# A change to a kernel

A Trainium2 kernel in raw Bass. Each change is traced through the code before it is run; then its result is given, and at the end why.

## The inputs

The reference program's inputs, by name, type and shape:

~~~text
x: float32 [625, 1024]
src: int32 [10000]
dst: int32 [10000]
L0_gnn_W: float32 [1024, 1024]
L0_gnn_b: float32 [1024]
L0_ffn_lin0_w: float32 [1024, 1024]
L0_ffn_lin0_b: float32 [1024]
L0_ffn_swi1_w1: float32 [1024, 1024]
L0_ffn_swi1_b1: float32 [1024]
L0_ffn_swi1_w2: float32 [1024, 1024]
L0_ffn_swi1_b2: float32 [1024]
L0_ffn_gate_w: float32 [8, 1024]
L0_ffn_exp_w1: float32 [8, 1024, 1024]
L0_ffn_exp_w3: float32 [8, 1024, 1024]
L0_ffn_exp_w2: float32 [8, 1024, 1024]
L0_ffn_sh_w1: float32 [1024, 2048]
L0_ffn_sh_w3: float32 [1024, 2048]
L0_ffn_sh_w2: float32 [2048, 1024]
L0_ffn_lin1_w: float32 [1024, 1024]
L0_ffn_lin1_b: float32 [1024]
L0_ffn_swi2_w1: float32 [1024, 1024]
L0_ffn_swi2_b1: float32 [1024]
L0_ffn_swi2_w2: float32 [1024, 1024]
L0_ffn_swi2_b2: float32 [1024]
~~~

## The kernel

This version passes the check below. Parts that the changes do not touch are left out, as marked.

~~~python
import concourse.bass as bass
from concourse import mybir
from contextlib import ExitStack
T = 625
D = 1024
EDGES = 10000
EXPERTS = 8
TOP = 4
P = 128
KC = D // P
TT = 125
NT = T // TT
HT = 314
# ... lines 14 to 38 left out
def build(nc, x, src, dst, gnn_b, biases, gate, stream, out):
# ... lines 40 to 51 left out
    x1_dram = nc.dram_tensor("x1_dram", (T, D), f32).ap()
    ctx = ExitStack()
    with ctx:
        def sb(name, shape, dt):
            return ctx.enter_context(nc.sbuf_tensor(name, shape, dt))
        def sem(name):
            return ctx.enter_context(nc.semaphore(name))
# ... lines 59 to 61 left out
        rows = sb("rows", [P, NT, D], f32)
# ... lines 63 to 105 left out
        acc = ctx.enter_context(nc.psum_tensor("acc", [P, 8, 512], f32))
# ... lines 107 to 166 left out
        HK = KC // 2
# ... lines 168 to 177 left out
        p1, u2 = [yr[:, (HK + n) * HT:(HK + n + 1) * HT] for n in range(2)]
# ... lines 179 to 182 left out
        def quads_until(q, t):
            return quad_place(q, t) + 1
        def lows_until(q, t):
            return DVE_QUADS.index(t) + 1 if q == 0 else len(DVE_QUADS) + NQ * (q - 1) + t + 1
        class Seven:
            def __init__(self, n, lin, swi, gated, b_lin, b_gate, b_up, pairs):
                self.n, self.lin, self.swi, self.gated = n, lin, swi, gated
                self.b_lin, self.b_gate, self.b_up, self.pairs = b_lin, b_gate, b_up, pairs
                self.xs, self.sums, self.quads = n * KC, n * HK, n * NQ * KC
                self.splits, self.quad_sums = n * (HK + 1), n * 4 * KC
                self.pool_lows, self.dve_lows = n * len(POOL_QUADS), n * (len(DVE_QUADS) + NQ * (KC - 1))
                self.p1, self.u, self.c = n * KC, n * 3 * KC, n * (3 * KC + 1)
# ... lines 195 to 197 left out
            def raw_free(self, eng, q):
                last_raw = max(RAW_QUADS, key=lambda t: quad_place(q, t))
                eng.wait_ge(quad_hi, self.quads + quads_until(q, last_raw))
# ... lines 201 to 215 left out
        def ysum(m):
            return rows[:, :, :].rearrange("p i d -> p (i d)")[:, m * TP:(m + 1) * TP]
# ... lines 218 to 220 left out
        unit_done = sem("unit_done")
        const_ready = sem("const_ready")
        tri_set = sem("tri_set")
        dst_loaded = sem("dst_loaded")
        src_loaded = sem("src_loaded")
        x_loaded = [sem(f"x_loaded{i}") for i in range(NT)]
        small_loaded = sem("small_loaded")
        onehot_ready = sem("onehot_ready")
        onehot_used = sem("onehot_used")
        upper_ready = sem("upper_ready")
        high_copied = sem("high_copied")
        counts_read = sem("counts_read")
        banks_read = sem("banks_read")
        counts_hi = sem("counts_hi")
        counts_lo = sem("counts_lo")
        deg_done = sem("deg_done")
        deg_root = sem("deg_root")
        dis_ready = sem("dis_ready")
        act_chain = sem("act_chain")
        squares_ready = sem("squares_ready")
        shift_ready = sem("shift_ready")
        root_ready = sem("root_ready")
        xn_ready = sem("xn_ready")
        xt_done = sem("xt_done")
        xt_hi = sem("xt_hi")
        xt_lo = sem("xt_lo")
        x_again = sem("x_again")
        gnn_copy = sem("gnn_copy")
        gnn_tp = sem("gnn_tp")
        gnn_half = sem("gnn_half")
        gnn_hi = sem("gnn_hi")
        gnn_lo = sem("gnn_lo")
        agg_done = sem("agg_done")
        gnn_x1 = sem("gnn_x1")
        ln_var = sem("ln_var")
        ln_root = sem("ln_root")
        ln_rows = sem("ln_rows")
        ln_tp = sem("ln_tp")
        ln_hi = sem("ln_hi")
        ln_lo = sem("ln_lo")
        pads_zero = sem("pads_zero")
        x1_saved = sem("x1_saved")
        x1_back = sem("x1_back")
# ... lines 264 to 269 stand in the diff
                if gates:
                    self.silu = sem(name + "_silu")
                    self.prod = sem(name + "_prod")
                if parts:
                    self.hi = sem(name + "_hi")
                    self.lo = sem(name + "_lo")
        swi1 = Stage("swi1", U_SWI1)
        sha = Stage("sha", U_SHA)
        exp = Stage("exp", U_EXP)
        shb = Stage("shb", U_SHB)
        xs_lo = sem("xs_lo")
        swi2 = Stage("swi2", U_SWI2, parts=False)
        TWO = (Seven(0, U_LIN0, U_SWI1, swi1, B_LIN0, B_S1A, B_S1B, LIN0_PAIRS),
               Seven(1, U_LIN1, U_SWI2, swi2, B_LIN1, B_S2A, B_S2B, (0, 1) * HK))
        sha_y = sem("sha_y")
        shb_sum = sem("shb_sum")
        shb_dhi = sem("shb_dhi")
        shb_dlo = sem("shb_dlo")
        h_tp = sem("h_tp")
        h_copied = sem("h_copied")
        h_saved = sem("h_saved")
        gate_split = sem("gate_split")
        gate_loaded = sem("gate_loaded")
        logits_summed = sem("logits_summed")
        logits_copied = sem("logits_copied")
        logits_done = sem("logits_done")
        shifted = sem("shifted")
        exped = sem("exped")
        mask_ready = sem("mask_ready")
        slots_done = sem("slots_done")
        routed = sem("routed")
        order_ready = sem("order_ready")
        oh_ready = sem("oh_ready")
        tok_done = sem("tok_done")
        tok_copied = sem("tok_copied")
        gathered = sem("gathered")
        now_ready = sem("now_ready")
        gather_go = sem("gather_go")
        save_go = sem("save_go")
        xe_tp = sem("xe_tp")
        xe_hi = sem("xe_hi")
        xe_lo = sem("xe_lo")
        yt_copied = sem("yt_copied")
# ... lines 313 to 320 left out
        o_rows = sem("o_rows")
        xs_ready = sem("xs_ready")
        t_sum = sem("t_sum")
# ... lines 324 to 329 left out
        quad_done = sem("quad_done")
        p1_saved = sem("p1_saved")
        u_done = sem("u_done")
# ... lines 333 to 370 left out
        SPREAD = TT // 16 * 16
        LAST_STORES = ((7, 3, NT, 7), (8, 0, 2, 3), (9, 0, 3, 7), (10, 2, NT, 3))
        x1_tiles = x1_dram.rearrange("(i p) d -> p i d", p=TT)
        out_tiles = out.rearrange("(i p) d -> p i d", p=TT)
        def load_x(eng, i):
            for r0, r1 in ((0, SPREAD), (SPREAD, TT)):
                eng.dma_start(rows[r0:r1, i, :], x[i * TT + r0:i * TT + r1, :]).then_inc(x_loaded[i], 16)
        @block.sync
        def _(sp):
# ... lines 380 to 395 left out
            def load_seven(L):
# ... lines 397 to 400 left out
                for p in range(HK):
                    for s, u in enumerate((2 * p, 2 * (p + HK), 2 * p + 1, 2 * (p + HK) + 1)):
# ... lines 403 to 405 left out
                        elif s % 2 == 0:
# ... lines 407 to 410 left out
            load_seven(TWO[0])
            for s in range(RING):
                if s % 2 == 0:
                    TWO[0].raw_free(sp, KC - 2 + s // 2)
# ... lines 415 to 424 left out
            load_seven(TWO[1])
            for count, i0, i1, m in LAST_STORES:
                sp.wait_ge(o_rows, count)
                sp.dma_start(out_tiles[SPREAD:TT, i0:i1, m * P:(m + 1) * P],
                             rows[SPREAD:TT, i0:i1, m * P:(m + 1) * P]).then_inc(out_saved, 16)
        def arrived(eng, u, off):
            s = off % RING
            if isinstance(u, int):
                eng.wait_ge(raw_loaded[s], 16 * ((u + off) // RING + 1))
                if U_SHA <= u + off < U_SHA + RING:
                    eng.wait_ge(quad_done, NQ * KC - 6 + 2 * (u + off - U_SHA))
                elif u + off >= RING:
# ... lines 437 to 444 left out
        def split_lo(u, off, count=1):
# ... lines 446 to 450 left out
            for c0 in (0, D // 2):
                c = slice(c0, c0 + D // 2)
# ... lines 453 to 456 left out
        def _(pool):
# ... lines 458 to 492 left out
            def quad_lows(L):
                L.loaded(pool, 0)
                for t in POOL_QUADS:
                    n = quad_place(0, t)
                    pool.wait_ge(quad_hi, L.quads + n + 1)
# ... lines 498 to 501 left out
            quad_lows(TWO[0])
            def gather(e):
# ... lines 504 to 507 left out
                for n, (c0, cn) in enumerate(SLOT_TILES):
# ... lines 509 to 516 left out
            def save_y(e):
                pool.wait_ge(y_copied, e * KC + KC)
                pool.sem_inc(save_go, 1)
                for n, (c0, cn) in enumerate(SLOT_TILES):
                    pool.dma_start(y_dram[bass.ds(e * CAP + c0, cn), :],
                                   yrow[0:cn, n, :]).then_inc(y_saved, 16)
            pool.wait_ge(xe_tp, KC)
            gather(1)
            with pool.Fori(1, EXPERTS - 1) as e:
                save_y(e - 1)
                pool.wait_ge(xe_tp, e * KC + KC)
                gather(e + 1)
            save_y(EXPERTS - 2)
            save_y(EXPERTS - 1)
            with pool.If(fullest(pool) > CAP):
                pool.wait_ge(y_saved, 16 * 3 * EXPERTS)
                pool.wait_ge(xe_tp, EXPERTS * KC)
                pool.iota(ov_iota, [[1, OV_ALL]], base=CAP, channel_multiplier=0,
                          allow_small_or_imprecise_dtypes=True).then_inc(ov_ready, 1)
                with pool.Fori(0, OV_ROUNDS) as c:
                    with pool.Fori(0, EXPERTS) as e:
                        n = c * EXPERTS + e
                        pool.wait_ge(ov_tok_copied, n + 1)
                        pool.sem_inc(ov_go, 1)
                        pool.indirect_dma_start(out=ov_in, out_offset=None, in_=h_rows_dram,
                                                in_offset=bass.IndirectOffsetOnAxis(ap=now_tok[:, 0:1], axis=0)
                                                ).then_inc(ov_gathered, 16)
                        pool.wait_ge(ov_y, n * KC + KC)
                        pool.sem_inc(ov_go, 1)
                        pool.dma_start(ov_dram[bass.ds(e * OV_ALL + c * OV_SLOTS, OV_SLOTS), :],
                                       ov_out).then_inc(ov_saved, 16)
                        pool.wait_ge(ov_saved, n * 16 + 16)
                        pool.sem_inc(ov_go, 1)
                pool.wait_ge(ov_routed, 1)
                for n in range(NT * TOP):
                    i, k = divmod(n, TOP)
                    if n >= 1:
                        pool.wait_ge(ov_used, n)
                    pool.indirect_dma_start(out=ov_in[0:TT, :], out_offset=None, in_=ov_dram,
                                            in_offset=bass.IndirectOffsetOnAxis(ap=ov_idx[0:TT, k, i:i + 1], axis=0)
                                            ).then_inc(ov_back, 16)
                pool.wait_ge(ov_added, 2 * NT)
            pool.wait_ge(y_saved, 16 * 3 * EXPERTS)
            pool.wait_ge(xe_tp, EXPERTS * KC)
            for i in range(NT):
                for k in range(TOP):
                    if i >= 1:
                        pool.wait_ge(back_used, TOP * (i - 1) + k + 1)
                    pool.indirect_dma_start(out=back_slot(k), out_offset=None, in_=y_dram,
                                            in_offset=bass.IndirectOffsetOnAxis(
# ... lines 567 to 572 stand in the diff
            act.activation(rstd[0:TT, 0:1], ones[0:TT, 0:1], ACT.Sqrt)
            act.wait_ge(src_loaded, 16)
            act.activation(src_f[0:TT, :], idx_i[0:TT, EC:2 * EC], ACT.Copy).then_inc(act_chain, 1)
            def squares(i):
                act.wait_ge(act_chain, i + 2)
                return act.activation(h_hi[0:TT, i, :], rows[0:TT, i, :], ACT.Square, bias=sums[0:TT, 0, i:i + 1],
                                      accum_out=sums[0:TT, 1, i:i + 1])
            for i in range(NT):
                act.wait_ge(x_loaded[i], 32)
                act.activation(h_lo[0:TT, i, :], rows[0:TT, i, :], ACT.Copy, scale=-1.0 / D,
                               accum_out=sums[0:TT, 0, i:i + 1]).then_inc(act_chain, 1)
                if i >= 1:
                    squares(i - 1)
            squares(NT - 1).then_inc(squares_ready, 1)
            split_hi(0, 0)
            act.wait_ge(shift_ready, 1)
            act.activation(rstd[0:TT, :], mv[0:TT, :, 1], ACT.Sqrt).then_inc(root_ready, 1)
            act.wait_ge(shift_ready, 2)
            def normalise(i):
                act.activation(rows[0:TT, i, :], rows[0:TT, i, :], ACT.Identity, scale=rstd[0:TT, i:i + 1],
                               bias=sums[0:TT, 2, i:i + 1]).then_inc(xn_ready, 1)
            def xt_high(i):
                for q in range(2):
                    n = 2 * i + q
                    act.wait_ge(xt_done, n + 1)
                    act.activation(a_hi[:, 4 * q:4 * q + 4, i * TT:(i + 1) * TT],
                                   acc[:, XB[n], 0:4 * TT].rearrange("p (k t) -> p k t", k=4),
                                   ACT.Copy).then_inc(xt_hi, 1)
            normalise(0)
            for i in range(1, NT):
                normalise(i)
                xt_high(i - 1)
            xt_high(NT - 1)
            split_hi(0, 1)
            split_hi(0, 2)
            act.dma_start(rows[0:TT, :, :], x.rearrange("(i p) d -> p i d", p=TT)).then_inc(x_again, 16)
            act.wait_ge(small_loaded, 32)
            def h_high(m):
                act.wait_ge(gnn_tp, 2 * m + 1)
                o = slice(m * P, (m + 1) * P)
                act.activation(h_hi[0:TT, 0:4, o], acc[0:TT, 5, :].rearrange("p (i d) -> p i d", d=P),
                               ACT.Copy).then_inc(gnn_hi, 1)
            def h_high_last(m):
# ... lines 616 to 666 left out
            def save_x1(i):
                act.dma_start(x1_dram[i * TT:(i + 1) * TT, :], rows[0:TT, i, :]).then_inc(x1_saved, 16)
# ... lines 669 to 698 left out
            def quad_high(L, q, t):
                n = quad_place(q, t)
                if n >= 8:
                    act.wait_ge(quad_done, L.quads + n - 7)
# ... lines 703 to 709 left out
            def t_highs(L, kk):
                act.wait_ge(t_sum, L.sums + kk + 1)
# ... lines 712 to 740 left out
            def quads(L, after_first, after_highs, after_all):
                for q in range(KC):
                    p, w = divmod(q, 2)
                    is_gate = w == 0
                    more = q + 1 < KC
                    if more:
                        quad_high(L, q + 1, 0)
                    act.wait_ge(quad_done, L.quads + quads_until(q, 0))
                    if q >= 1:
                        act.wait_ge(c_done, L.c + 3 * q - 1)
                    act.activation(p1, acc[:, 0, 0:HT], ACT.Copy).then_inc(p1_saved, 1)
                    after_first(q)
                    if more:
                        for t in (1, 2, 3):
                            quad_high(L, q + 1, t)
                    after_highs(q)
                    if is_gate:
                        if p >= 1:
                            act.wait_ge(L.gated.prod, 4 * p)
                        gate_quad(L, C22, 1, p + HK, 3 * q + 1)
                        gate_quad(L, C11, 0 if q else 4, p, 3 * q + 2)
                    if more and q >= 1:
                        for t in (4, 5, 6):
                            quad_high(L, q + 1, t)
                    after_all(q)
                    if is_gate:
                        gate_quad(L, C21, 3, p + HK, 3 * q + 3)
                        gate_quad(L, C12, 2 if q else 5, p, 3 * q + 3)
                    if q == 0:
                        for t in (4, 5, 6):
                            quad_high(L, 1, t)
            def out_high(p, side):
                m = p + HK * (1 - side)
                act.wait_ge(swi1.prod, 4 * p + 3 + side)
                if p == HK - 1:
                    act.wait_ge(quad_done, quads_until(KC - 1, 5))
                act.activation(a_hi[:, m, 0:HT + HL], prod[:, 1 - side, 0:HT + HL], ACT.Copy).then_inc(swi1.hi, 1)
            def h_rows(p, side):
                m = p + HK * (1 - side)
                act.wait_ge(h_tp, 2 * p + side + 1)
                act.activation(rows[0:TT, 0:4, m * P:(m + 1) * P],
                               acc[0:TT, TPB, :].rearrange("p (i d) -> p i d", d=P), ACT.Copy)
                act.activation(rows[0:TT, 4, m * P:(m + 1) * P], acc[0:TT, TPB + 1, 0:P],
# ... lines 784 to 802 left out
            linear_high(TWO[0])
            quads(TWO[0], pair_high, far_rows, near_rows)
# ... lines 805 to 807 left out
            act.dma_start(h_rows_dram.rearrange("(i p) d -> p i d", p=TT), rows[0:TT, :, :]).then_inc(h_saved, 16)
# ... lines 809 to 816 left out
            for m in range(KC):
# ... lines 818 to 821 left out
                act.activation(halves(ysum(m)), acc_dense(m % 2), ACT.Copy).then_inc(sha_y, 1)
# ... lines 823 to 834 left out
                for m in range(KC):
                    split_hi(base, UNITS_UP + m + 3)
                    act.wait_ge(unit_done, base + (UNITS_UP + m + 1))
                    if m >= 2:
                        act.wait_ge(y_tp, e * KC + (m - 1))
                    act.activation(prod[:, m % 2, 0:CAP], acc[:, m % 4, 0:CAP], ACT.Copy).then_inc(yt_copied, 1)
                    if nxt:
                        expert_in_hi(e + 1, m)
            with act.Fori(0, EXPERTS - 1) as e:
                expert(e, True)
            expert(EXPERTS - 1, False)
            with act.If(fullest(act) > CAP):
                act.wait_ge(y_tp, EXPERTS * KC)
                with act.Fori(0, OV_ROUNDS) as c:
                    with act.Fori(0, EXPERTS) as e:
                        n = c * EXPERTS + e
                        own = act.value_load(order_i[0:1, bass.ds(e, 1)], min_val=0, max_val=EXPERTS - 1)
                        def load_unit(j, count):
                            act.dma_start(ov_raw, stream[bass.ds(own * UNITS_EXPERT + U_EXP + j, 1), :, :]
                                          .rearrange("u p n -> (u p) n")).then_inc(ov_loaded, 16)
                            act.wait_ge(ov_loaded, count * 16 + 16)
                            act.activation(w_hi[:, OVS, :], ov_raw, ACT.Copy).then_inc(ov_hi, 1)
                            act.wait_ge(ov_unit, count + 1)
                        act.wait_ge(ov_xt, n + 1)
                        for q in range(2):
                            act.activation(e_hi[:, 4 * q:4 * q + 4, 0:OV_SLOTS],
                                           acc[:, TPB + 1 + q, :].rearrange("p (k t) -> p k t", k=4),
                                           ACT.Copy).then_inc(ov_xhi, 1)
                        with act.Fori(0, KC) as m:
                            load_unit(m * 2, n * UNITS_EXPERT + m * 2)
                            load_unit(m * 2 + 1, n * UNITS_EXPERT + m * 2 + 1)
                            act.activation(silu[:, 0:OV_SLOTS], acc[:, 2, 0:OV_SLOTS], ACT.Silu).then_inc(ov_silu, 1)
                            act.wait_ge(ov_prod, n * KC + m + 1)
                            act.activation(g_hi[:, bass.ds(m, 1), 0:OV_SLOTS].rearrange("p m t -> p (m t)"),
                                           prod[:, 0, 0:OV_SLOTS], ACT.Copy).then_inc(ov_ghi, 1)
                        with act.Fori(0, KC) as m:
                            load_unit(m + UNITS_UP, n * UNITS_EXPERT + m + UNITS_UP)
                            act.activation(prod[:, 1, 0:OV_SLOTS], acc[:, 2, 0:OV_SLOTS], ACT.Copy).then_inc(ov_yt, 1)
                act.wait_ge(ov_added, 2 * NT)
            for m in range(KC):
                gated_pair(shb, m, b_hi, None)
            for m in range(KC):
                split_hi(U_SHB + UNITS_UP, m + 3)
# ... lines 878 to 909 stand in the diff
            dve.memset(acc[:, :, HL:HT], 0.0).then_inc(pads_zero, 1)
            def link(ins):
                chain[1] += 1
                ins.then_inc(chain[0], 1)
                dve.wait_ge(chain[0], chain[1])
            dve.wait_ge(dst_loaded, 16)
            dve.tensor_copy(dst_f[0:TT, :], idx_i[0:TT, 0:EC])
            dve.wait_ge(act_chain, 1)
            link(dve.tensor_scalar(src_v[0:TT, :], src_f[0:TT, :], float(HT), None, ALU.is_ge))
            link(dve.scalar_tensor_tensor(out=src_m[0:TT, :], in0=src_v[0:TT, :], scalar=-float(HT),
                                          in1=src_f[0:TT, :], op0=ALU.mult, op1=ALU.add))
            link(dve.tensor_scalar(src_v[0:TT, :], src_v[0:TT, :], float(BASE - 1), 1.0, ALU.mult, ALU.add))
            dve.wait_ge(const_ready, 6)
            def onehots(j, s):
                dve.tensor_scalar(oh_dst[0:TT, s, 0:T], iota[0:TT, 0:T], dst_f[0:TT, j], None, ALU.is_equal)
                dve.tensor_scalar(oh_src[0:TT, s, :], iota[0:TT, 0:HT], src_m[0:TT, j], src_v[0:TT, j],
                                  ALU.is_equal, ALU.mult).then_inc(onehot_ready, 1)
            def iteration(it, part=range(OHR)):
                for s in part:
                    if isinstance(it, int):
                        if it >= 1:
                            dve.wait_ge(onehot_used, it * OHR + s + 1 - OHR)
                        onehots(slice(it * OHR + s, it * OHR + s + 1), s)
                    else:
                        dve.wait_ge(onehot_used, it * OHR + (s + 1 - OHR))
                        onehots(bass.ds(it * OHR + s, 1), s)
            def decode(g, i):
                if i == 0:
                    dve.wait_ge(onehot_used, sum(GROUPS[:g + 1]))
                r = rows_of(i)
                v = acc[0:r, i, 0:HT]
                upper = upper_i[i % 2][0:r, :]
                low, high = counts[0:r, i, 0:HT], counts[0:r, i, HT:TP]
                if g == 0:
                    if i >= 2:
                        dve.wait_ge(high_copied, i - 1)
                    dve.tensor_scalar(upper, v, 1.0 / BASE, -0.5 + 2.0 ** -6, ALU.mult,
                                      ALU.add).then_inc(upper_ready, 1)
                    dve.wait_ge(upper_ready, i + 1)
                    dve.scalar_tensor_tensor(out=low, in0=upper, scalar=-float(BASE), in1=v,
                                             op0=ALU.mult, op1=ALU.add).then_inc(banks_read, 1)
                else:
                    link(dve.tensor_scalar(upper, v, 1.0 / BASE, -0.5 + 2.0 ** -6, ALU.mult, ALU.add))
# ... lines 953 to 1040 left out
            def gathered_rows(n):
                r, q = AGG[n]
                dve.wait_ge(agg_done, n + 1)
                o = rows[0:TT, r, q * 512:(q + 1) * 512]
# ... lines 1045 to 1048 left out
            def ln_normal(i):
# ... lines 1050 to 1055 left out
                dve.tensor_scalar(grow[0:TT, i % 3, :], rows[0:TT, i, :], mv[0:TT, i, 0:1], rstd[0:TT, i:i + 1],
# ... lines 1057 to 1117 left out
            def sums_first(L, q, between=None):
                L.loaded(dve, q)
                if q >= 1:
                    dve.wait_ge(dve_quad_lo, L.dve_lows + lows_until(q - 1, DVE_QUADS[-1] if q == 1 else NQ - 1))
                w = 2 * (q % 2)
                a11, a21, a22 = raw[:, w, 0:HW], raw[:, w + 1, 0:HW], raw[:, w + 1, HW:D]
                dve.tensor_tensor(S_TMP["S1"], a21, a22, ALU.add).then_inc(s_sum, 1)
                dve.tensor_tensor(S_TMP["S3"], a11, a21, ALU.subtract).then_inc(s_sum, 1)
                if between is not None:
                    between()
                dve.wait_ge(s_sum, L.quad_sums + 4 * q + 1)
                dve.tensor_tensor(S_TMP["S2"], S_TMP["S1"], a11, ALU.subtract).then_inc(s_sum, 1)
            def sum_last(L, q):
                dve.wait_ge(s_sum, L.quad_sums + 4 * q + 3)
                if q == 1:
                    dve.wait_ge(pool_quad_lo, L.pool_lows + len(POOL_QUADS))
                elif q >= 2:
                    dve.wait_ge(dve_quad_lo, L.dve_lows + lows_until(q - 1, 6))
                dve.tensor_tensor(S_TMP["S4"], raw[:, 2 * (q % 2), HW:D], S_TMP["S2"],
                                  ALU.subtract).then_inc(s_sum, 1)
            def quad_low(L, q, t):
                n = quad_place(q, t)
                dve.wait_ge(quad_hi, L.quads + n + 1)
                dve.tensor_tensor(wlo8[:, n % 8, :], quad_source(q, t), whi8[:, n % 8, :].bitcast(f32),
                                  ALU.subtract).then_inc(dve_quad_lo, 1)
            def t_sums(kk):
# ... lines 1144 to 1147 left out
                dve.tensor_tensor(t4_tmp[:, kk, :], far[:, 0:HT], t_tmp[:, 1, :], ALU.subtract).then_inc(t_sum, 1)
            def t_lows(L, kk):
                dve.wait_ge(t_high, L.splits + kk + 1)
                dve.tensor_tensor(t_lo_q[:, :, kk, :], t_tmp[:, 0:2, :], t_hi_q[:, :, kk, :].bitcast(f32), ALU.subtract)
                dve.tensor_tensor(b_lo[:, kk, HT:TP], t_tmp[:, 2, :], b_hi[:, kk, HT:TP].bitcast(f32),
                                  ALU.subtract).then_inc(t_low, 1)
            def linear_low(L):
                for j, m in enumerate(LIN1_ORDER):
                    if j + 3 < KC:
                        weight_low(L.lin, j + 3, 1 + UNITS_UP if L.n == 0 and j + 4 == KC else 1)
                    dve.wait_ge(xs_ready, L.xs + j + 1)
                    link(dve.memset(ysum(m)[:, HT + HL:TP], 0.0))
                    n = HT if m < HK else TP
                    dve.tensor_tensor(b_lo[:, m, 0:n], ysum(m)[:, 0:n], b_hi[:, m, 0:n].bitcast(f32),
                                      ALU.subtract).then_inc(xs_lo, 1)
                    if j >= 2 and j % 2 == 0:
                        t_lows(L, j // 2 - 1)
                    if j % 2 == 1:
                        t_sums(j // 2)
                    if j == 4:
                        sums_first(L, 0)
                        sum_last(L, 0)
                    if j == 6:
                        for t in (1, 2, 3):
                            quad_low(L, 0, t)
                t_lows(L, HK - 1)
                dve.wait_ge(t_high, L.splits + HK + 1)
                if L.n == 0:
                    hi, lo, full = a_hi[:, HK - 1:KC:HK, :], a_lo[:, HK - 1:KC:HK, :], t4_flat
                else:
                    hi, lo, full = a_hi[:, 0:HK, 0:HT], a_lo[:, 0:HK, 0:HT], t4_tmp
                dve.tensor_tensor(lo, full, hi.bitcast(f32), ALU.subtract).then_inc(t_low, 1)
                quad_low(L, 0, 5)
            def add_in_place(bank, other, n, done=True):
                c = acc[:, bank, 0:n]
                ins = dve.tensor_tensor(c, c, other, ALU.add)
                if done:
                    ins.then_inc(c_done, 1)
            def quad_sums(L, turned, take_out, middle_out, far_out, near_out):
                for q in range(KC):
                    p, w = divmod(q, 2)
                    is_gate = w == 0
                    more = q + 1 < KC
                    def product(c, bank, m, done):
                        dve.wait_ge(c_done, L.c + done)
# ... lines 1193 to 1210 stand in the diff
                            sum_last(L, q + 1)
                        third_sum()
                    if is_gate and p >= 1:
                        take_out(p - 1, 0)
                    if q == 0:
                        quad_low(L, 1, 0)
                    elif more:
                        quad_low(L, q + 1, 2)
                    dve.wait_ge(quad_done, L.quads + quads_until(q, 3))
                    dve.wait_ge(u_done, L.u + 3 * q + 2)
                    dve.tensor_tensor(acc[:, 1, 0:HL], acc[:, 2, 0:HL], u4_u3[:, 1, 0:HL], ALU.add).then_inc(c_done, 1)
                    dve.tensor_tensor(u4_u3[:, 0, 0:HL], acc[:, 2, 0:HL], u2[:, 0:HL], ALU.add).then_inc(u_done, 1)
                    if not is_gate:
                        dve.wait_ge(L.gated.silu, 4 * p + 4)
                        if p >= 1:
                            dve.wait_ge(turned, 2 * p)
                        product(C22, 1, p + HK, 3 * q + 1)
                    if q == 0:
                        quad_low(L, 1, 1)
                    elif more:
                        quad_low(L, q + 1, 3)
                    dve.wait_ge(quad_done, L.quads + quads_until(q, 4))
                    add_in_place(0 if q else 4, p1, HT)
                    if is_gate and p >= 1:
                        take_out(p - 1, 1)
                    if not is_gate:
                        product(C11, 0, p, 3 * q + 2)
                    if not more:
                        middle_out()
                    dve.wait_ge(u_done, L.u + 3 * q + 3)
                    if q == 0:
                        dve.wait_ge(quad_done, L.quads + NQ)
                        add_in_place(5, u4_u3[:, 0, 0:HL], HL, done=False)
                        add_in_place(3, u4_u3[:, 1, :], HT)
                        quad_low(L, 1, 2)
                        quad_low(L, 1, 3)
                        sum_last(L, 1)
                        quad_low(L, 1, 4)
                    elif more:
                        quad_low(L, q + 1, 4)
                        dve.wait_ge(quad_done, L.quads + quads_until(q, 6))
                        both_c = acc[:, 2:4, 0:HT]
                        dve.tensor_tensor(both_c, both_c, u4_u3, ALU.add).then_inc(c_done, 1)
                    else:
                        dve.wait_ge(quad_done, L.quads + quads_until(q, 5))
# ... lines 1256 to 1258 left out
                        dve.wait_ge(quad_done, L.quads + quads_until(q, 6))
# ... lines 1260 to 1262 left out
                    if more:
                        quad_low(L, q + 1, 5)
                    if more and not is_gate:
                        product(C21, 3, p + HK, 3 * q + 3)
                        product(C12, 2, p, 3 * q + 3)
                    if more:
                        quad_low(L, q + 1, 6)
# ... lines 1270 to 1284 left out
            linear_low(TWO[0])
            quad_sums(TWO[0], h_tp, out_low, next_lows, lambda: None, last_lows)
# ... lines 1287 to 1454 left out
            ys = rows[:, :, :].rearrange("p i d -> p (i d)")[:, 0:KC * TP].rearrange("p (k t) -> p k t", t=TP)
# ... lines 1456 to 1546 left out
            def out_rows(p, side):
                dve.wait_ge(o_tp, 2 * p + side + 1)
                if side == 0:
                    dve.wait_ge(x1_back, 32 * (p + 1))
                m = p + HK * (1 - side)
                r = rows[0:TT, 0:4, m * P:(m + 1) * P]
                dve.tensor_tensor(r, acc[0:TT, TPB, :].rearrange("p (i d) -> p i d", d=P), r, ALU.add)
                r = rows[0:TT, 4, m * P:(m + 1) * P]
                dve.tensor_tensor(r, tp_tokens(0, 4), r, ALU.add).then_inc(o_rows, 1)
            def last_rows(turn, bank, i0, i1):
                dve.wait_ge(o_tp, turn)
                if turn == 7:
                    dve.wait_ge(x1_back, 32 * HK)
                m = 7 if turn % 2 == 1 else 3
                r = rows[0:TT, i0:i1, m * P:(m + 1) * P]
                dve.tensor_tensor(r, acc[0:TT, bank, 0:(i1 - i0) * P].rearrange("p (i d) -> p i d", d=P), r,
                                  ALU.add).then_inc(o_rows, 1)
# ... lines 1564 to 1569 left out
            linear_low(TWO[1])
            quad_sums(TWO[1], o_tp, out_rows, lambda: None, last_far, last_near)
        @block.tensor
        def _(pe):
# ... lines 1574 to 1591 left out
            def xt_turn(i):
                pe.wait_ge(xn_ready, i + 1)
                for q in range(2):
# ... lines 1595 to 1597 left out
                    for k in range(4):
                        last = pe.transpose(acc[:, XB[n], k * TT:(k + 1) * TT],
                                            rows[0:TT, i, (4 * q + k) * P:(4 * q + k + 1) * P],
# ... lines 1601 to 1778 left out
            def first_ready(L, t, k):
# ... lines 1780 to 1782 left out
                elif t <= 3:
                    pe.wait_ge(t_high, L.splits + k + 1)
                    pe.wait_ge(t_low, L.splits + k + 1)
                elif t == 5:
# ... lines 1787 to 1790 left out
            def quad_product(L, q, t, between=None):
                n = quad_place(q, t)
                bank = QUAD_BANK[t] if q else FIRST_BANK[t]
                pe.wait_ge(quad_hi, L.quads + n + 1)
# ... lines 1795 to 1800 left out
                if t == 0:
                    if q == 0:
                        pe.wait_ge(xs_ready, L.xs + KC - 1)
                    elif q == 1:
                        pe.wait_ge(p1_saved, L.p1 + 1)
                    else:
                        pe.wait_ge(read, reads + 2)
                elif t == 3 and q == 1:
                    pe.wait_ge(c_done, L.c + 1)
                    pe.wait_ge(u_done, L.u + 3)
                elif t == 1 and q >= 1:
                    pe.wait_ge(read, reads + 1)
                elif t == 2:
                    pe.wait_ge(xs_ready, L.xs + KC) if q == 0 else pe.wait_ge(read, reads + 3)
                elif t == 3 and q >= 1:
                    pe.wait_ge(read, reads + 4)
                elif t == 4 and q >= 1:
                    pe.wait_ge(p1_saved, L.p1 + q + 1)
                elif t == 5:
                    pe.wait_ge(u_done, L.u + 3 * q + 2)
                elif t == 6 and q >= 1:
                    pe.wait_ge(u_done, L.u + 3 * q + 3)
# ... lines 1823 to 1830 left out
                last.then_inc(quad_done, 1)
# ... lines 1832 to 1838 left out
            def gated(st, x_hi, x_lo, first_ready, after=None, freed=None, begun=False):
                for m in range(KC):
                    if m >= 1:
                        pe.wait_ge(st.silu, m)
                    elif freed is not None:
# ... lines 1844 to 1873 left out
            seven(TWO[0], h_turn, {})
# ... lines 1875 to 1883 left out
            def sha_extra(m):
# ... lines 1885 to 1908 left out
                if 3 <= m <= 6:
# ... lines 1910 to 1913 left out
                    for e in range(2):
                        for n, (c0, cn) in enumerate(SLOT_TILES):
                            for i in range(NT):
                                last = pe.matmul(acc[0:cn, TPB + 2, 4 * e + n:4 * e + n + 1],
                                                 onehot[0:TT, e, i, c0:c0 + cn], tok_id[0:TT, i:i + 1],
                                                 start=(i == 0), stop=(i == NT - 1))
                    last.then_inc(tok_done, 1)
            gated(sha, a_hi, a_lo, None, sha_extra, begun=True)
            def expert_in(e, m):
                if isinstance(e, int):
                    if m == 0:
                        pe.wait_ge(gathered, 16 * 3 * (e + 1))
                else:
                    if m == 0:
                        pe.wait_ge(gathered, e * (16 * 3) + 16 * 3)
                if m >= 2:
                    pe.wait_ge(xe_lo, e * KC + (m - 1))
                for n, (c0, cn) in enumerate(SLOT_TILES):
                    last = pe.transpose(acc[:, TPB + 2 + m % 2, c0:c0 + cn], grow[0:cn, n, m * P:(m + 1) * P],
                                        ident[0:cn, 0:cn])
                last.then_inc(xe_tp, 1)
            for m in range(KC):
                if m >= 2:
                    pe.wait_ge(sha_y, m - 1)
                elif m == 0:
                    pe.wait_ge(sha.silu, KC)
                else:
                    pe.wait_ge(sha.prod, KC)
                dense(U_SHA + UNITS_UP, m, b_hi, b_lo, both(sha.hi, sha.lo) if m == 0 else None)
                if m == 0:
                    pe.wait_ge(tok_copied, 4)
                expert_in(0, m)
            def turn_y(e, m):
                pe.wait_ge(yt_copied, e * KC + (m + 1))
                if m >= 2:
                    pe.wait_ge(y_copied, e * KC + (m - 1))
                for n, (c0, cn) in enumerate(SLOT_TILES):
                    last = pe.transpose(acc[0:cn, TPB + m % 2, n * P:(n + 1) * P], prod[:, m % 2, c0:c0 + cn],
                                        ident[:, :])
                last.then_inc(y_tp, 1)
            def expert(e, nxt):
                base = e * UNITS_EXPERT + U_EXP
                def in_ready(k):
                    pe.wait_ge(xe_hi, e * KC + (k + 1))
                    pe.wait_ge(xe_lo, e * KC + (k + 1))
                def hidden_ready(k):
                    pe.wait_ge(exp.hi, e * KC + (k + 1))
                    pe.wait_ge(exp.lo, e * KC + (k + 1))
                for j in range(UNITS_UP):
# ... lines 1963 to 1968 stand in the diff
                        pe.wait_ge(yt_copied, e * KC + (m - 3))
                    elif m == 0:
                        pe.wait_ge(exp.silu, e * KC + KC)
                    elif m == 1:
                        pe.wait_ge(exp.prod, e * KC + KC)
                    unit(base, UNITS_UP + m, g_hi, g_lo, (m % 4,), WIDTHS[e], hidden_ready if m == 0 else None)
                    if m >= 1:
                        turn_y(e, m - 1)
                    if nxt:
                        expert_in(e + 1, m)
                if not nxt:
# ... lines 1980 to 1986 stand in the diff
            expert(EXPERTS - 1, False)
            def shb_extra(m):
                if 2 <= m < NT + 2:
                    i = m - 2
                    pe.wait_ge(back_used, TOP * (i + 1))
                    for q in range(2):
                        if i >= 1:
                            pe.wait_ge(sum_used, 2 * (i - 1) + q + 1)
                        elif q == 0:
                            pe.wait_ge(y_copied, EXPERTS * KC)
                        for k in range(4):
                            last = pe.transpose(acc[:, TPB + q, k * TT:(k + 1) * TT],
                                                sum_slot(i)[:, (4 * q + k) * P:(4 * q + k + 1) * P],
                                                ident[0:TT, 0:TT])
                        last.then_inc(sum_tp, 1)
            with pe.If(over > CAP):
                pe.wait_ge(y_copied, EXPERTS * KC)
                pe.wait_ge(yt_copied, EXPERTS * KC)
                def ov_products(count, bank, x_hi, x_lo):
                    pe.wait_ge(ov_lo, count + 1)
                    for k in range(KC):
                        last = products([acc[:, bank, 0:OV_SLOTS]], w_hi[:, OVS, k * P:(k + 1) * P],
                                        w_lo[:, OVS, k * P:(k + 1) * P], [x_hi[:, k, 0:OV_SLOTS]],
                                        [x_lo[:, k, 0:OV_SLOTS]], k == 0, k == KC - 1)
                    last.then_inc(ov_unit, 1)
                with pe.Fori(0, OV_ROUNDS) as c:
                    with pe.Fori(0, EXPERTS) as e:
                        n = c * EXPERTS + e
                        pe.wait_ge(ov_oh, n + 1)
                        for i in range(NT):
                            last = pe.matmul(acc[:, TPB, 0:1], ov_onehot[0:TT, i, :], tok_id[0:TT, i:i + 1],
                                             start=(i == 0), stop=(i == NT - 1))
                        last.then_inc(ov_tok, 1)
                        pe.wait_ge(ov_gathered, n * 16 + 16)
                        for k in range(KC):
                            last = pe.transpose(acc[:, TPB + 1 + k // 4, (k % 4) * P:(k % 4) * P + P],
                                                ov_in[:, k * P:(k + 1) * P], ident[:, :])
                        last.then_inc(ov_xt, 1)
                        with pe.Fori(0, KC) as m:
                            pe.wait_ge(ov_xlo, n * 2 + 2)
                            ov_products(n * UNITS_EXPERT + m * 2, 2, e_hi, e_lo)
                            ov_products(n * UNITS_EXPERT + m * 2 + 1, 3, e_hi, e_lo)
                        with pe.Fori(0, KC) as m:
# ... lines 2030 to 2045 left out
            for m in range(KC):
                if m >= 2:
                    pe.wait_ge(shb_sum, m - 1)
                elif m == 0:
# ... lines 2050 to 2053 left out
            for j in range(KC):
                if j >= 2:
                    pe.wait_ge(xs_ready, KC + j - 1)
                elif j == 0:
                    pe.wait_ge(shb_sum, KC - 1)
                dense(U_LIN1, j, a_hi, a_lo, both(shb_dhi, shb_dlo) if j == 0 else None)
            def o_turn(p, side):
                pe.wait_ge(swi2.prod, 4 * p + 3 + side)
                if p + side >= 1:
                    pe.wait_ge(o_rows, 2 * p + side)
                to_rows(prod[:, 1 - side, :], 0, o_tp)
            def last_turn(side, bank, i0, i1):
                for i in range(i0, i1):
                    last = pe.transpose(acc[0:TT, bank, (i - i0) * P:(i - i0 + 1) * P],
# ... lines 2068 to 2073 left out
            def near_tiles(k):
                if k == 2:
                    pe.wait_ge(swi2.prod, 4 * 3 + 2)
                    pe.wait_ge(o_rows, 6)
# ... lines 2078 to 2081 left out
            seven(TWO[1], o_turn, {5: far_tiles, 6: near_tiles})
# ... lines 2083 to 2123 left out
~~~

## The check

Each version is built for the chip and then run in the instruction-level simulator with its race detector on. The run must end, and the outputs must be finite and agree with the reference within bounds. A version can fail by a data race, a semaphore race, a deadlock, NaN or inf, wrong values, a read of memory that it has not written, or a refusal by the build. The simulator fills memory that was never written with NaN and refuses most reads of bytes that still belong to an earlier tile. The race detector takes semaphore waits and drains, with what follows from them, as order. Queue order serves between TensorE's matmuls and transposes, except in the row-tile case below; on another engine it does not order a compute instruction's write after an earlier compute instruction's read, whatever the distance. It also counts as data races, when nothing orders them, two engines on one PSUM bank and 32-partition quadrant, reads included; two matmuls from different row tiles of one tiling mode into one bank and quadrant; and two Pool instructions in which different Q7 cores both read or both write the same 16 partitions, the cores being counted from each operand's start partition. A wait on an engine's compute instruction covers its earlier compute instructions. Most reads of SBUF or PSUM bytes last written under another tensor's name are refused, padding included.

## Change 1, to the kernel above

~~~diff
--- before.py
+++ after.py
@@ -264,6 +264,7 @@
         dve_chain = sem("dve_chain")
         chain = [dve_chain, 0]
         out_saved = sem("out_saved")
+        pairs_saved = sem("pairs_saved")
         class Stage:
             def __init__(self, name, base, gates=True, parts=True):
                 self.base = base
@@ -567,6 +568,24 @@
                                                 ap=top_idx[0:TT, k, i:i + 1], axis=0)
                                             ).then_inc(back[k], 16)
             quad_lows(TWO[1])
+            def fetch_x1(p):
+                if p >= 1:
+                    pool.wait_ge(x1_back, 32 * p)
+                for m in (p, p + HK):
+                    pool.dma_start(rows[0:TT, :, m * P:(m + 1) * P], x1_tiles[:, :, m * P:(m + 1) * P]
+                                   ).then_inc(x1_back, 16)
+            def store(i0, i1, c0, c1):
+                for r0, r1 in ((0, SPREAD), (SPREAD, TT)):
+                    pool.dma_start(out_tiles[r0:r1, i0:i1, c0:c1], rows[r0:r1, i0:i1, c0:c1]).then_inc(pairs_saved, 16)
+            pool.wait_ge(t_sum, len(TWO) * HK)
+            for p in range(HK):
+                fetch_x1(p)
+            pool.wait_ge(o_rows, 4)
+            store(0, NT, 0, 2 * P)
+            store(0, NT, HK * P, (HK + 2) * P)
+            pool.wait_ge(o_rows, 6)
+            store(0, NT, 2 * P, 3 * P)
+            store(0, NT, (HK + 2) * P, (HK + 3) * P)
         @block.scalar
         def _(act):
             act.wait_ge(const_ready, 3)
@@ -878,32 +897,13 @@
                 act.wait_ge(shb_sum, m + 1)
                 act.activation(a_hi[:, m, :], prod[:, m % 2, :], ACT.Copy).then_inc(shb_dhi, 1)
             linear_high(TWO[1])
-            def fetch_x1(p):
-                if p >= 1:
-                    act.wait_ge(x1_back, 32 * p)
-                for m in (p, p + HK):
-                    act.dma_start(rows[0:TT, :, m * P:(m + 1) * P], x1_tiles[:, :, m * P:(m + 1) * P]
-                                  ).then_inc(x1_back, 16)
-            fetch_x1(0)
-            def store(i0, i1, c0, c1):
-                for r0, r1 in ((0, SPREAD), (SPREAD, TT)):
-                    act.dma_start(out_tiles[r0:r1, i0:i1, c0:c1], rows[r0:r1, i0:i1, c0:c1]).then_inc(out_saved, 16)
-            def fetch_next(q):
-                if q % 2 == 1 and q + 1 < KC:
-                    fetch_x1(q // 2 + 1)
-                if q == 5:
-                    act.wait_ge(o_rows, 4)
-                    store(0, NT, 0, 2 * P)
-                    store(0, NT, HK * P, (HK + 2) * P)
-            quads(TWO[1], lambda q: None, lambda q: None, fetch_next)
-            act.wait_ge(o_rows, 6)
-            store(0, NT, 2 * P, 3 * P)
-            store(0, NT, (HK + 2) * P, (HK + 3) * P)
+            quads(TWO[1], lambda q: None, lambda q: None, lambda q: None)
             for count, i0, i1, m in LAST_STORES:
                 act.wait_ge(o_rows, count)
                 act.dma_start(out_tiles[0:SPREAD, i0:i1, m * P:(m + 1) * P],
                               rows[0:SPREAD, i0:i1, m * P:(m + 1) * P]).then_inc(out_saved, 16)
-            act.wait_ge(out_saved, (4 + len(LAST_STORES)) * 32)
+            act.wait_ge(pairs_saved, 4 * 32)
+            act.wait_ge(out_saved, len(LAST_STORES) * 32)
             act.wait_ge(x1_saved, 16 * NT)
         @block.vector
         def _(dve):
@@ -1193,18 +1193,28 @@
                         n = c.stop - c.start
                         dve.scalar_tensor_tensor(out=pw[:, c], in0=acc[:, bank, 0:n], scalar=bias[:, L.b_up, m:m + 1],
                                                  in1=silu4[:, c], op0=ALU.add, op1=ALU.mult).then_inc(L.gated.prod, 1)
-                    if more and q >= 1:
+                    def second_sum():
+                        dve.wait_ge(p1_saved, L.p1 + q + 1)
+                        dve.wait_ge(quad_done, L.quads + quads_until(q, 1))
+                        dve.tensor_tensor(u2, acc[:, 1, 0:HT], p1, ALU.add).then_inc(u_done, 1)
+                    if more and q >= 2:
                         sums_first(L, q + 1)
                         quad_low(L, q + 1, 0)
-                    dve.wait_ge(p1_saved, L.p1 + q + 1)
-                    dve.wait_ge(quad_done, L.quads + quads_until(q, 1))
-                    dve.tensor_tensor(u2, acc[:, 1, 0:HT], p1, ALU.add).then_inc(u_done, 1)
+                    if q == 1:
+                        sums_first(L, 2, second_sum)
+                    else:
+                        second_sum()
                     def third_sum():
                         dve.wait_ge(quad_done, L.quads + quads_until(q, 2))
                         dve.wait_ge(u_done, L.u + 3 * q + 1)
                         dve.tensor_tensor(u4_u3[:, 1, :], acc[:, 3, 0:HT], u2, ALU.add).then_inc(u_done, 1)
                     if q == 0:
                         sums_first(L, 1, third_sum)
+                    elif q == 1:
+                        third_sum()
+                        quad_low(L, 2, 0)
+                        quad_low(L, 2, 1)
+                        sum_last(L, 2)
                     else:
                         if more:
                             quad_low(L, q + 1, 1)
@@ -1963,6 +1973,8 @@
                     m = j // 2
                     if m >= 2:
                         pe.wait_ge(exp.silu if j % 2 == 0 else exp.prod, e * KC + (m - 1))
+                    if e == 0 and j in (0, 2):
+                        pe.wait_ge(sha_y, KC - 1 + j // 2)
                     unit(base, j, e_hi, e_lo, (j % 4,), WIDTHS[e], in_ready if j == 0 else None)
                 for m in range(KC):
                     if m >= 4:
@@ -1980,7 +1992,6 @@
                     pe.wait_ge(yt_copied, e * KC + KC - 2)
                     dense(U_SHB, 0, a_hi, a_lo)
                 turn_y(e, KC - 1)
-            pe.wait_ge(sha_y, KC)
             for e in range(EXPERTS - 1):
                 expert(e, True)
             over = fullest(pe)
~~~

### Trace

**Step 1. The diff, hunk by hunk.**
- A new semaphore, `pairs_saved`.
- Pool: after `quad_lows(TWO[1])` it waits `t_sum`, issues four `fetch_x1(p)` into `rows`, then stores pairs from `rows` to `out`. Semaphores: `x1_back`, `o_rows`, `pairs_saved`.
- ACT: loses `fetch_x1`, `store`, `fetch_next` and their waits on `x1_back` and `o_rows` 4 and 6. The final waits become `pairs_saved` 128 and `out_saved` `len(LAST_STORES) * 32`.
- DVE `quad_sums`: at q = 1 the second sum moves between S3 and S2, and the third sum moves before `quad_low(2, 0)`, `quad_low(2, 1)` and `sum_last(2)`. Banks 1 and 3; `u2`, `u4_u3`, `s_sum`, `u_done`, `dve_quad_lo`.
- PE: `sha_y` KC before the experts is replaced by `sha_y` 7 at j = 0 and 8 at j = 2 of expert 0. Banks 0 to 3.

**Step 2. Final counts.** Does each last wait equal what is added? Pool calls `store` four times with two DMAs each, 8 × 16 = 128 = `4 * 32`. `out_saved` gets four from ACT and four from SP, 8 × 16 = 128 = `len(LAST_STORES) * 32`. Both are full totals, so no partial DMA increments meet a wait. With three compute columns per half stored by Pool and m = 3 and 7 by `LAST_STORES`, every column of `out` is written once.

**Step 3. Early fetch into `rows`.** `ysum(m)` is a view of `rows`, so may the fetch overwrite a live sum? Pool waits `t_sum` ≥ 2 × 4 = 8. `L.sums` is n × HK, and `t_highs` waits `L.sums + kk + 1`, so there is one increment per kk and the eighth comes from `t_sums(3)` of TWO[1]. In `linear_low` that call sits at j = 7, after `dve.tensor_tensor(b_lo[:, m, 0:n], ysum(m)[:, 0:n], ...)` of j = 7. The increment is on the last instruction of `t_sums`, and a wait covers DVE's earlier ones, the `ysum` memsets included.

What of ACT accesses to `ysum`? DVE waits `xs_ready, L.xs + j + 1` before it uses `ysum(m)` and `b_hi`, so ACT's writing of them is before `t_sum` 8 by transitivity. The body of `linear_high` is left out. What follows the last `t_sum` on DVE reads `t_tmp` and `t4_tmp`, whose placement is not printed. The old fetch of column pair 0 was also ordered only after what ACT had waited for by the end of `linear_high`, with DVE's `t4_tmp` read free to follow, so a flat view of those in `rows` would already have raced.

**Step 4. Pairs 1 to 3 arriving earlier.** Formerly they were issued at q = 1, 3, 5. Does any printed line use those columns of `rows` in between? `p1` and `u2` are in `yr`, and they are live through the old fetches of every column, so they are not in `rows`. The printed readers in the quads of TWO[1] are `out_rows` and `last_rows`, which wait `x1_back` 32(p + 1) or 128. Pool issues pair p only after `x1_back` reaches 32p, so at p = 0, 1, 3 the totals are 32, 64, 128 and no later DMA can fill an earlier count. The Trainium skill's DMA page says that intermediate values do not tell which bytes have landed.

The read of `x1_dram` needs `x1_saved`. The earlier wait, if on ACT before `linear_high(TWO[1])`, reaches Pool through `xs_ready` and `t_sum`; its line is left out and the old fetch shows none beside it either.

**Step 5. Pool's stores.** `o_rows` 4 means `out_rows` for p = 0 and 1, both sides: columns 0, 4, 1, 5. The stores take columns 0 to 1 and 4 to 5. `o_rows` 6 adds 2 and 6. DVE's later writes touch other columns. A plain DRAM/SBUF DMA is legal from Pool with no cast; the largest has 125 × 5 = 625 runs of 512 bytes. Nothing on Pool follows, and the semaphores that Pool waits on here are raised only by DVE and its own DMAs.

**Step 6. ACT without the removed waits.** Does ACT need `o_rows` 4 or 6? Printed ACT lines in `quads` guard `p1` by `c_done`, gates by `prod`, and the last stores by `o_rows` 7 to 10. None leaned on the removed ones.

**Step 7. DVE at q = 1, deadlock.** S2 of quad 2 now waits for `second_sum`, which needs `p1_saved` 2. ACT at q = 1 runs `quad_high(L, 2, 0)` first, then `p1`. Does t = 0 need S2? Bank 0 holds the product saved as `p1`, which is then added both into u2 and into C11 with product 4; that is the A11 product, a raw quad. So ACT reaches `p1` without S2. Next, ACT's `quad_high(2, 1)` needs S2; DVE passes `second_sum` once `quad_done` of (1, 1) comes. The lows of q = 1, t = 0 to 6, were all issued in trip q = 0, so PE can run (1, 0) to (1, 2) from them; its `read` waits concern q = 0, a gate quad finished by ACT. Then `third_sum` passes, and `quad_low(2, 1)` finds `quad_hi` 16. No cycle closes.

**Step 8. DVE at q = 1, order and counts.** `s_sum` goes 9 (S1), 10 (S3), 11 (S2), 12 (S4), as `sum_last` expects with 4 × 2 + 3. `u_done` is 4 then 5, as before. `dve_quad_lo` still gets t = 0, 1, 2, … for q = 2.

Does a write lose its guard by moving up? `u2` was last read at q = 0 by the instruction that makes `u_done` 3, and DVE waited `u_done, L.u + 3 * q + 3` there. `u4_u3[:, 1]` was last read by the bank 3 add, counted in `c_done` 3; the wait on `quad_done` (1, 2) covers it, because PE waits `read, reads + 3` and the third gate waits `3 * q + 3`. `sums_first(2)` still waits for all q = 1 lows. For q = 0 and q ≥ 2, the last trip q = 7 included, the sequence is the old one.

**Step 9. PE and the `sha_y` waits.** Which banks do dense rows 6 and 7 occupy? `acc_dense` is left out, but `quad_product` shows it for the linear dense: t = 0 (bank 0) waits `xs_ready` KC − 1, t = 1 (bank 1) adds none, t = 2 (bank 3) waits KC. So an even row holds banks 0 and 1, an odd row 2 and 3. Unit j writes bank `j % 4`: j = 0 after `sha_y` 7 takes bank 0, j = 1 bank 1, j = 2 after `sha_y` 8 bank 2, j = 3 bank 3. ACT reading 2 and 3 meanwhile touches other banks; the Trainium skill's PSUM page makes the collision per bank and quadrant. `e` is a Python int here, since the expert loop is `range`. ACT raises `sha_y` 8 from dense work issued before the expert, so PE cannot hang there.

**Step 10. Weighing.** No fault was found on printed lines. The riskiest new access is Pool's DMA into `rows` over `ysum`, closed by `pool.wait_ge(t_sum, len(TWO) * HK)`; the residue is hidden overlays and the hidden `x1_saved` wait. The forecast is a pass.

Verdict before the run: it passes the check (chance of passing: 86 in 100).

### Result

The version passed the check. It also gave the right result on a Trainium2 chip.

## Why change 1 passed

A near version failed with a semaphore race:

~~~text
SemaphoreRace: SP (I-414) increments semaphore 154:out_saved from 128 to 144 and is not ordered after Pool (I-18396)'s wait for it >= 128, which can be met by Pool (I-874) (incremented it to 16), Pool (I-875) (incremented it to 32), Pool (I-876) (incremented it to 48), Pool (I-877) (incremented it to 64), Pool (I-879) (incremented it to 80), Pool (I-880) (incremented it to 96), Pool (I-881) (incremented it to 112), Pool (I-882) (incremented it to 128) and also by Pool (I-875) (incremented it to 32), Pool (I-876) (incremented it to 48), Pool (I-877) (incremented it to 64), Pool (I-879) (incremented it to 80), Pool (I-880) (incremented it to 96), Pool (I-881) (incremented it to 112), Pool (I-8 [cut]
~~~

From that version to this one:

~~~diff
--- before.py
+++ after.py
@@ -265,4 +265,5 @@
         chain = [dve_chain, 0]
         out_saved = sem("out_saved")
+        pairs_saved = sem("pairs_saved")
         class Stage:
             def __init__(self, name, base, gates=True, parts=True):
@@ -576,5 +577,5 @@
             def store(i0, i1, c0, c1):
                 for r0, r1 in ((0, SPREAD), (SPREAD, TT)):
-                    pool.dma_start(out_tiles[r0:r1, i0:i1, c0:c1], rows[r0:r1, i0:i1, c0:c1]).then_inc(out_saved, 16)
+                    pool.dma_start(out_tiles[r0:r1, i0:i1, c0:c1], rows[r0:r1, i0:i1, c0:c1]).then_inc(pairs_saved, 16)
             pool.wait_ge(t_sum, len(TWO) * HK)
             for p in range(HK):
@@ -902,5 +903,6 @@
                 act.dma_start(out_tiles[0:SPREAD, i0:i1, m * P:(m + 1) * P],
                               rows[0:SPREAD, i0:i1, m * P:(m + 1) * P]).then_inc(out_saved, 16)
-            act.wait_ge(out_saved, (4 + len(LAST_STORES)) * 32)
+            act.wait_ge(pairs_saved, 4 * 32)
+            act.wait_ge(out_saved, len(LAST_STORES) * 32)
             act.wait_ge(x1_saved, 16 * NT)
         @block.vector
~~~

It could most easily have broken at the completion count of the stores. Pool now issues the eight pair stores, while SP and ACT still issue four last stores each.

In the near version all sixteen DMAs raised `out_saved`: 16 × 16 = 256, which is `(4 + len(LAST_STORES)) * 32`. The message names a Pool wait for `out_saved` ≥ 128. Pool's own eight stores can meet it, and so can a second mix, whose list begins without I-874 before the message is cut, while SP's I-414 raises the same semaphore from 128 to 144, ordered neither after that wait nor after the increments that it counts. So 128 did not identify Pool's stores. The printed Pool section holds no such wait.

Here the stores end in `.then_inc(pairs_saved, 16)`. Only Pool raises that semaphore, and 8 × 16 = 128 = `4 * 32` is its whole total. `out_saved` keeps four DMAs each from SP and ACT, again 128 = `len(LAST_STORES) * 32`, the whole total. No other mix can reach either count.

The kernel before the change had ACT and SP share `out_saved`, but its one printed wait took the full 256. The deciding rule is the message's; the Trainium skill's DMA page agrees that with DMAs in flight on one semaphore, only a full count shows that all data has landed.

The trace in hindsight. Step 2 decided it, by counting both semaphores to full totals. Step 5, on the stores, has one false statement and one that is not supported. "the largest has 125 × 5 = 625 runs of 512 bytes" describes the fetch; the largest store is 112 × 5 = 560 runs of 1024 bytes, still legal. "Nothing on Pool follows" holds for the printed lines only: the near run shows a Pool wait, I-18396, so a wait of unprinted origin exists there, and likely here. Steps 3, 4, 7 and 9 rested on left-out lines: `linear_high`, `x1_saved`, which quads are raw, `acc_dense` and the bank tables. The pass settles in the simulator the doubts over hidden overlays and the x1 saves, and the reported chip run gave the right result.

To carry over. When DMAs move to another engine's queue, list every queue that raises their semaphore and check each wait on it; a wait below the full total of a semaphore shared by unordered queues can be met by the wrong DMAs, as `out_saved` ≥ 128 could be, unless each increment that it does not count is ordered after the wait or after the increments that it counts.
